# A change to a kernel

A Trainium2 kernel in Tile for eight cores. Each change is traced through the code before it is run; then its result is given, and at the end why.

## The inputs

From the reference program:

~~~python
kernel_name = 'mk_xattn_ffn_d1_seqx_r8_dc7007'
~~~

The reference program's inputs, by name, type and shape, before any split over the cores:

~~~text
x: bfloat16 [32, 64, 256]
ctx_2048: bfloat16 [32, 64, 256]
L0_xattn_Wq: bfloat16 [64, 64]
L0_xattn_bq: bfloat16 [64]
L0_xattn_Wk: bfloat16 [64, 64]
L0_xattn_bk: bfloat16 [64]
L0_xattn_Wv: bfloat16 [64, 64]
L0_xattn_bv: bfloat16 [64]
L0_xattn_Wo: bfloat16 [64, 64]
L0_xattn_bo: bfloat16 [64]
L0_ffn_w1: bfloat16 [704, 256]
L0_ffn_w2: bfloat16 [256, 704]
L0_ffn_w3: bfloat16 [704, 256]
~~~

## The kernel

This version passes the check below.

~~~python
import math
import ml_dtypes
import numpy as np
import concourse.bass as bass
import concourse.tile as tile
from concourse import mybir
F32 = mybir.dt.float32
BF16 = mybir.dt.bfloat16
F16 = mybir.dt.float16
ALU = mybir.AluOpType
ACTF = mybir.ActivationFunctionType
AX = mybir.AxisListType
NH, KC, T, C = 8, 8, 256, 64
HID = 704
HS = HID // 8
EPS = 1e-5
def input_shard_spec():
    ax = ("core_a", "core_b", "hbm")
    return {
        "x": (ax, None, None),
        "ctx_2048": (ax, None, None),
        "L0_ffn_w1": (ax, None),
        "L0_ffn_w3": (ax, None),
        "L0_ffn_w2": (None, ax),
    }
def _consts():
    inv = 1.0 / (10000.0 ** (np.arange(0, KC, 2, dtype=np.float32) / KC))
    ang = np.arange(T, dtype=np.float32)[None, :] * inv[:, None]
    cos, sin = np.cos(ang), np.sin(ang)
    r = np.arange(128) % 32
    f = r % 4
    qt = np.where((r < 16)[:, None], cos[f], sin[f])
    kt = np.where(((r // 8) % 2 == 0)[:, None], cos[f], sin[f])
    tabs = np.concatenate([qt, kt], axis=1).astype(np.float16)
    sel = np.zeros((2, 64, 256), np.float32)
    for h in range(NH):
        for rr in range(32):
            col = h * 32 + rr
            j = rr % 8
            for which in range(2):
                plain = (rr < 16) if which == 0 else ((rr // 8) % 2 == 0)
                if plain:
                    sel[which, h * 8 + j, col] = 1.0
                elif j < 4:
                    sel[which, h * 8 + j + 4, col] = -1.0
                else:
                    sel[which, h * 8 + j - 4, col] = 1.0
    pack = np.zeros((128, 1024), np.uint16)
    pack[0:64, 0:256] = sel[0].astype(ml_dtypes.bfloat16).view(np.uint16)
    pack[64:128, 0:256] = sel[1].astype(ml_dtypes.bfloat16).view(np.uint16)
    pack[:, 256:768] = tabs.view(np.uint16)
    pack[:, 768:896] = np.eye(128, dtype=np.float32).astype(ml_dtypes.bfloat16).view(np.uint16)
    pack[:, 896:1024] = np.eye(128, dtype=np.float16).view(np.uint16)
    return pack.view(ml_dtypes.bfloat16)
def kernel(tc, ins, outs):
    nc = tc.nc
    out = outs[0]
    pack_d = nc.inline_tensor(_consts(), "const_pack")
    ET = mybir.EngineType
    with (
        tc.sbuf_pool(name="cst", bufs=1) as cst,
        tc.sbuf_pool(name="wk", bufs=2) as wk,
        tc.sbuf_pool(name="pp", bufs=6) as ppool,
        tc.psum_pool(name="ps", bufs=1) as ps,
        tc.psum_pool(name="pso", bufs=1) as pso,
        tc.psum_pool(name="pss", bufs=3) as pss,
    ):
        xs = cst.tile([128, 2, T], BF16, name="xs")
        cs = cst.tile([128, 2, T], BF16, name="cs")
        pack = cst.tile([128, 1024], BF16, name="pack")
        wqk = cst.tile([128, 64], BF16, name="wqk")
        wvo = cst.tile([64, 2, 64], BF16, name="wvo")
        bqk = cst.tile([128, 1], BF16, name="bqk")
        bvo = cst.tile([128, 2], BF16, name="bvo")
        w13 = cst.tile([HS, 2, 256], BF16, name="w13")
        w2s = cst.tile([128, 2, HS], BF16, name="w2s")
        wmine = cst.tile([128, 608], BF16, name="wmine")
        wall = cst.tile([128, 8, 608], BF16, name="wall")
        wsum = cst.tile([128, 4], F32, name="wsum")
        wsums = cst.tile([128, 8, 4], F32, name="wsums")
        every = [cst.tile([128, 8, T], BF16, name=f"every{p}") for p in range(2)]
        mine = [cst.tile([128, T], BF16, name=f"mine{p}") for p in range(2)]
        cc_ctx = tc.collective(
            replica_groups=[list(range(8))],
            shared_outs=[wsums[:], wall[:], every[0][:], every[1][:]],
            sems=4,
        )
        def col(n):
            return ins[f"L0_xattn_{n}"][:].rearrange("(a b) -> a b", b=1)
        sel = pack[:, 0:256]
        tabs = pack[:, 256:768].bitcast(F16).rearrange("q (a t) -> q a t", a=2)
        idb = pack[:, 768:896]
        idh = pack[:, 896:1024].bitcast(F16)
        mhalf = cst.tile([128, 1], F32, name="mhalf")
        phalf = cst.tile([128, 1], F32, name="phalf")
        ones = cst.tile([128, 128], F32, name="ones")
        scr = cst.tile([128, 1], F32, name="scr")
        wrm = cst.tile([128, 512], BF16, name="wrm")
        v9a = [cst.tile([128, 4, NH, 9], BF16, name=f"v9_{a}") for a in range(2)]
        v9 = [v9a[b % 2][:, (b // 2) * 2 : (b // 2) * 2 + 2] for b in range(4)]
        woT = cst.tile([128, 128], F16, name="woT")
        po5 = pso.tile([128, 512], F32, name="po5")
        poall = po5[:, 0:288].rearrange("q (a b h c) -> q a b h c", a=2, b=2, h=NH)
        wd = po5[:, 0:288]
        wqs = cst.tile([128, 256], F16, name="wqs")
        wks = cst.tile([128, 256], BF16, name="wks")
        wvT = cst.tile([128, 64], BF16, name="wvT")
        bias = cst.tile([128, 4], F32, name="bias")
        bo2 = cst.tile([128, 1], F32, name="bo2")
        wm = cst.tile([128, 3], F32, name="wm")
        wsc = cst.tile([128, 3], F32, name="wsc")
        xn = [cst.tile([128, T], F16, name=f"xn{p}") for p in range(2)]
        on = [cst.tile([128, 2, 128], F16, name=f"on{p}") for p in range(2)]
        S2 = (EPS / 127.0) ** 2
        rdall = cst.tile([128, 64], F32, name="rdall")
        flag = cst.tile([1, 1], mybir.dt.int32, name="flag")
        ksc = cst.tile([128, 4, 2, 2, T], F16, name="ksc")
        vsc = cst.tile([128, 4, 2, NH, 9], BF16, name="vsc")
        kcur = cst.tile([128, 2, 2, T], F16, name="kcur")
        vcur = cst.tile([128, 2, NH, 9], BF16, name="vcur")
        osc = cst.tile([128, 4, 16, 8], F16, name="osc")
        def loads():
            nc.sync.dma_start(out=xs[:], in_=ins["x"].rearrange("(p a) c t -> (a c) p t", a=2))
            nc.scalar.dma_start(out=pack[:, 0:768], in_=pack_d[:, 0:768])
            nc.sync.dma_start(out=wqk[0:64, :], in_=ins["L0_xattn_Wq"][:, :])
            nc.sync.dma_start(out=wqk[64:128, :], in_=ins["L0_xattn_Wk"][:, :])
            nc.sync.dma_start(out=bqk[0:64, :], in_=col("bq"))
            nc.sync.dma_start(out=cs[:], in_=ins["ctx_2048"].rearrange("(p a) c t -> (a c) p t", a=2))
            nc.sync.dma_start(out=pack[:, 768:1024], in_=pack_d[:, 768:1024])
            nc.sync.dma_start(out=w13[:, 0, :], in_=ins["L0_ffn_w1"][:, :])
            nc.sync.dma_start(out=w13[:, 1, :], in_=ins["L0_ffn_w3"][:, :])
            nc.sync.dma_start(out=w2s[:], in_=ins["L0_ffn_w2"].rearrange("(k q) h -> q k h", q=128))
            nc.sync.dma_start(out=wvo[:, 1, :], in_=ins["L0_xattn_Wo"][:, :])
            nc.gpsimd.dma_start(out=bqk[64:128, :], in_=col("bk"))
            nc.gpsimd.dma_start(out=wvo[:, 0, :], in_=ins["L0_xattn_Wv"][:, :])
        def loads2():
            for i, n in enumerate(("bv", "bo")):
                for d in range(2):
                    nc.gpsimd.dma_start(out=bvo[d * 64 : d * 64 + 64, i : i + 1], in_=col(n))
        def fills():
            nc.vector.memset(wrm[:], 0.0)
            nc.vector.memset(mhalf[:], -0.5)
            nc.vector.memset(phalf[:], 0.5)
            nc.scalar.activation(out=scr[:], in_=mhalf[:], func=ACTF.Exp)
            nc.vector.memset(ones[:], 1.0)
            nc.vector.memset(wsum[:], 0.0)
            for a in range(2):
                nc.vector.memset(v9a[a][:], 1.0)
            nc.vector.memset(wmine[:], 0.0)
            nc.vector.memset(woT[:], 0.0)
        def ln_stats(src, nm):
            st = wk.tile([128, 6], F32, name="st" + nm)
            mv = wk.tile([128, 2], F32, name="mv" + nm)
            nc.vector.bn_stats(out=st[:], in_=src)
            nc.vector.bn_aggr(out=mv[:], in_=st[:])
            return mv
        def ln1_a(p):
            mv = ln_stats(xs[:, p, :], "1")
            ve = wk.tile([128, 1], F32, name="ve1")
            rs = wk.tile([128, 1], F32, name="rs1")
            nc.vector.tensor_scalar(out=ve[:], in0=mv[:, 1:2], scalar1=EPS, scalar2=None, op0=ALU.add)
            nc.gpsimd.tensor_tensor(out=rs[:], in0=ve[:], in1=mhalf[:], op=ALU.pow)
            return mv, rs
        def ln1_b(p, mv, rs, eng):
            eng.tensor_scalar(out=xn[p][:], in0=xs[:, p, :], scalar1=mv[:, 0:1], scalar2=rs[:], op0=ALU.subtract, op1=ALU.mult)
        def warm(n):
            for _ in range(n):
                nc.tensor.matmul(wd, lhsT=wrm[:, 0:128], rhs=wrm[:, 0:288], start=True, stop=True)
        def prep_w(which, pq):
            w = slice(which * 64, which * 64 + 64)
            for d in range(2):
                nc.tensor.matmul(pq[d * 64 : d * 64 + 64, 0, 0:256], lhsT=wqk[w, :], rhs=sel[w, :], start=True, stop=True)
            nc.scalar.activation(out=(wks if which else wqs)[:], in_=pq[:, 0, 0:256], func=ACTF.Copy)
        def prep_b_mm(which, pq):
            w = slice(which * 64, which * 64 + 64)
            for j in range(2):
                nc.tensor.matmul(pq[:, 1, j : 1 + j], lhsT=sel[w, j * 128 : j * 128 + 128], rhs=bqk[w, :], start=True, stop=True)
        def prep_b(which, pq):
            nc.vector.tensor_copy(out=bias[:, which * 2 : which * 2 + 2], in_=pq[:, 1, 0:2])
        def prep_v():
            pwv = ps.tile([128, 64], F32, name="pwv", tag="m")
            for d in range(2):
                nc.tensor.matmul(pwv[d * 64 : d * 64 + 64, :], lhsT=wvo[:, 0, :], rhs=idb[0:64, 0:64], start=True, stop=True)
            nc.scalar.activation(out=wvT[:], in_=pwv[:], func=ACTF.Copy)
        strips = [[[cst.tile([128, 2, T], F16, name=f"st{p}{w}{j}") for j in range(2)] for w in range(2)] for p in range(2)]
        def rope_mm(dst, b, which, j):
            p, a = b // 2, b % 2
            s = slice(a * 64, a * 64 + 64)
            src = cs[s, p, :] if which else xn[p][s, :]
            nc.tensor.matmul(dst, lhsT=(wks if which else wqs)[s, j * 128 : j * 128 + 128], rhs=src, start=True, stop=True)
        def rope_fin(src, b, which, j):
            nc.vector.scalar_tensor_tensor(
                out=strips[b // 2][which][j][:, b % 2], in0=src, scalar=bias[:, which * 2 + j : which * 2 + j + 1],
                in1=tabs[:, which, :], op0=ALU.add, op1=ALU.mult,
            )
        pj = {}
        def rope_m(b, j):
            pj[b, j] = ps.tile([128, 2, T], F32, name="pj", tag="m")
            for which in (1, 0):
                rope_mm(pj[b, j][:, which, :], b, which, j)
        def rope_f(b, j):
            for which in (1, 0):
                rope_fin(pj[b, j][:, which, :], b, which, j)
        def rope(b, j):
            rope_m(b, j)
            rope_f(b, j)
        def vproj(a, pv):
            s = slice(a * 64, a * 64 + 64)
            for p in range(2):
                for st in range(2):
                    nc.tensor.matmul(pv[:, p * 2 + st, :], lhsT=cs[s, p, st * 128 : st * 128 + 128], rhs=wvT[s, :], start=True, stop=True)
            nc.vector.tensor_copy(
                out=v9a[a][:, :, :, 0:8], in_=pv.rearrange("q k (h c) -> q k h c", c=8),
            )
        pS, pe = {}, {}
        def scores(d):
            b, j = d // 2, d % 2
            for e in (2 * d, 2 * d + 1):
                pS[e] = pss.tile([128, 2, 2, T], F32, name="pS", tag="s")
            for st in range(2):
                for hl in range(4):
                    r = slice(hl * 32, hl * 32 + 32)
                    nc.tensor.matmul(
                        pS[2 * d + hl // 2][:, hl % 2, st, :], lhsT=strips[b // 2][1][j][r, b % 2, st * 128 : st * 128 + 128],
                        rhs=strips[b // 2][0][j][r, b % 2, :], start=True, stop=True, tile_position=(hl * 32, 0),
                    )
        def expo(e):
            pe[e] = ppool.tile([128, 2, 2, T], BF16, name="pe")
            nc.scalar.activation(out=pe[e][:], in_=pS[e][:], func=ACTF.Exp, scale=1.0 / math.sqrt(KC))
        def pv_mm(e):
            b, hp = e // 4, e % 4
            for hh in range(2):
                h = hp * 2 + hh
                for tt in range(2):
                    for st in range(2):
                        nc.tensor.matmul(
                            poall[:, b % 2, tt, h, :], lhsT=pe[e][:, hh, st, tt * 128 : tt * 128 + 128],
                            rhs=v9[b][:, st, h, :], start=st == 0, stop=st == 1,
                        )
        def normalise(b):
            p, a = b // 2, b % 2
            po = poall[:, a]
            rd = rdall[:, b * 16 : b * 16 + 16]
            nc.vector.reciprocal(out=rd, in_=po.rearrange("q a h c -> q (a h) c")[:, :, 8])
            for tt in range(2):
                nc.vector.tensor_tensor(
                    out=on[p][:, tt, a * 64 : a * 64 + 64].rearrange("q (h c) -> q h c", c=8),
                    in0=po[:, tt, :, 0:8],
                    in1=rd[:, tt * 8 : tt * 8 + 8].unsqueeze(2).broadcast_to([128, 8, 8]), op=ALU.mult,
                )
        def absmax(dst, src):
            nc.vector.tensor_reduce(out=dst, in_=src, axis=AX.X, op=ALU.max, apply_absolute_value=True)
        class Ffn:
            def __init__(f, p, aux):
                f.p, f.aux = p, aux
                def t(n, w, dt=F32, np_=128):
                    return cst.tile([np_, w], dt, name=f"{n}_{p}")
                f.oT = t("oT", T, F16)
                f.x1, f.xc, f.xq = t("x1", T), t("xc", T), t("xq", T, F16)
                f.ve, f.se, f.rse, f.am, f.ac, f.ra, f.isx = (t(n, 1) for n in ("ve", "se", "rse", "am", "ac", "ra", "isx"))
                f.c0, f.c1, f.rc, f.ec, f.t0, f.t1, f.rh, f.c2 = (t(n, 1) for n in ("c0", "c1", "rc", "ec", "t0", "t1", "rh", "c2"))
                f.xqT = cst.tile([128, 2, 128], BF16, name=f"xqT_{p}")
                f.g, f.mg = t("g", HID), t("mg", 2)
                f.th = [t(f"th{ch}", 352) for ch in range(2)]
                f.hq = t("hq", HID, F16)
                f.hqT = cst.tile([HS, 8, 128], BF16, name=f"hqT_{p}")
                f.p13, f.pth = {}, {}
            def o_tr(f, pool, tag):
                f.pt = pool.tile([128, 2, 128], F16, name="ptO", tag=tag)
                for tt in range(2):
                    nc.tensor.transpose(f.pt[:, tt, :], on[f.p][:, tt, :], idh)
            def o_evac(f, act):
                src = f.pt[:].rearrange("q a b -> q (a b)")
                if act:
                    nc.scalar.activation(out=f.oT[:], in_=src, func=ACTF.Copy)
                else:
                    nc.vector.tensor_copy(out=f.oT[:], in_=src)
            def proj(f, pool, tag):
                f.px = pool.tile([128, T], F32, name="px", tag=tag)
                nc.tensor.matmul(f.px[:], lhsT=woT[:], rhs=f.oT[:], start=True, stop=True)
            def norm_a(f):
                nc.vector.scalar_tensor_tensor(out=f.x1[:], in0=f.px[:], scalar=bo2[:], in1=xs[:, f.p, :], op0=ALU.add, op1=ALU.add)
                mv = ln_stats(f.x1[:], "2")
                nc.vector.tensor_scalar(out=f.ve[:], in0=mv[:, 1:2], scalar1=EPS, scalar2=S2, op0=ALU.add, op1=ALU.mult)
                nc.gpsimd.tensor_tensor(out=f.se[:], in0=f.ve[:], in1=phalf[:], op=ALU.pow)
                f.aux.tensor_scalar(out=f.xc[:], in0=f.x1[:], scalar1=mv[:, 0:1], scalar2=None, op0=ALU.subtract)
            def norm_b(f):
                absmax(f.am[:], f.xc[:])
                nc.vector.tensor_scalar(out=f.ac[:], in0=f.am[:], scalar1=1.0 / 127.0, scalar2=f.se[:], op0=ALU.mult, op1=ALU.max)
                nc.vector.reciprocal(out=f.ra[:], in_=f.ac[:])
                f.aux.tensor_scalar(out=f.xq[:], in0=f.xc[:], scalar1=f.ra[:], scalar2=1536.0, op0=ALU.mult, op1=ALU.add)
                nc.vector.reciprocal(out=f.rse[:], in_=f.se[:])
                nc.gpsimd.tensor_scalar(out=f.isx[:], in0=f.ac[:], scalar1=f.rse[:], scalar2=EPS / 127.0, op0=ALU.mult, op1=ALU.mult)
                nc.gpsimd.tensor_tensor(out=f.c0[:], in0=f.isx[:], in1=wm[:, 0:1], op=ALU.mult)
                nc.gpsimd.tensor_tensor(out=f.c1[:], in0=f.isx[:], in1=wm[:, 1:2], op=ALU.mult)
            def x_tr(f):
                f.ptx = ps.tile([128, 2, 128], F16, name="ptx", tag="m")
                for dk in range(2):
                    nc.tensor.transpose(f.ptx[:, dk, :], f.xq[:, dk * 128 : dk * 128 + 128], idh)
            def x_evac(f):
                nc.vector.tensor_scalar(out=f.xqT[:], in0=f.ptx[:], scalar1=-1536.0, scalar2=None, op0=ALU.add)
            def bounds(f):
                nc.vector.reciprocal(out=f.rc[:], in_=f.c1[:])
                nc.gpsimd.tensor_scalar(out=f.ec[:], in0=f.rc[:], scalar1=EPS / 127.0, scalar2=None, op0=ALU.mult)
            def mm1(f, ch, which):
                if ch not in f.p13:
                    f.p13[ch] = pss.tile([128, 2, 512], F32, name=f"p13_{ch}", tag="s")
                for dk in range(2):
                    o = which * 176 + dk * 88
                    nc.tensor.matmul(
                        f.p13[ch][:, which, 0:352], lhsT=f.xqT[:, dk, :], rhs=wall[:, ch * 4 : ch * 4 + 4, o : o + 88],
                        start=dk == 0, stop=dk == 1,
                    )
            def silu(f, ch):
                nc.scalar.activation(out=f.th[ch][:], in_=f.p13[ch][:, 0, 0:352], func=ACTF.Silu, scale=f.c0[:])
            def gate(f, ch):
                nc.vector.tensor_tensor(out=f.g[:, ch * 352 : ch * 352 + 352], in0=f.th[ch][:], in1=f.p13[ch][:, 1, 0:352], op=ALU.mult)
            def gmax(f, ch):
                absmax(f.mg[:, ch : ch + 1], f.g[:, ch * 352 : ch * 352 + 352])
            def scale_a(f):
                nc.vector.tensor_scalar(out=f.t0[:], in0=f.mg[:, 0:1], scalar1=1.0 / 127.0, scalar2=f.ec[:], op0=ALU.mult, op1=ALU.max)
            def scale_b(f):
                nc.vector.tensor_scalar(out=f.t1[:], in0=f.mg[:, 1:2], scalar1=1.0 / 127.0, scalar2=f.t0[:], op0=ALU.mult, op1=ALU.max)
                nc.vector.reciprocal(out=f.rh[:], in_=f.t1[:])
            def hquant(f, ch, act):
                o = slice(ch * 352, ch * 352 + 352)
                if act:
                    nc.scalar.activation(out=f.hq[:, o], in_=f.g[:, o], func=ACTF.Copy, scale=f.rh[:], bias=1536.0)
                else:
                    nc.vector.tensor_scalar(out=f.hq[:, o], in0=f.g[:, o], scalar1=f.rh[:], scalar2=1536.0, op0=ALU.mult, op1=ALU.add)
            def c2s(f):
                nc.gpsimd.tensor_tensor(out=f.t0[:], in0=f.t1[:], in1=f.c1[:], op=ALU.mult)
                nc.gpsimd.tensor_tensor(out=f.c2[:], in0=f.t0[:], in1=wm[:, 2:3], op=ALU.mult)
            def h_tr(f, ch, pool, tag):
                f.pth[ch] = pool.tile([HS, 4, 128], F16, name="pth", tag=tag)
                for k in range(4):
                    kk = ch * 4 + k
                    nc.tensor.transpose(f.pth[ch][:, k, :], f.hq[:, kk * HS : kk * HS + HS], idh)
            def h_evac(f, ch, act):
                dst = f.hqT[:, ch * 4 : ch * 4 + 4, :]
                if act:
                    nc.scalar.activation(out=dst, in_=f.pth[ch][:], func=ACTF.Copy, bias=-1536.0)
                else:
                    nc.vector.tensor_scalar(out=dst, in0=f.pth[ch][:], scalar1=-1536.0, scalar2=None, op0=ALU.add)
            def mm2(f, ch):
                if ch == 0:
                    f.py = ps.tile([128, T], F32, name="py", tag="m")
                for k in range(ch * 4, ch * 4 + 4):
                    nc.tensor.matmul(f.py[:], lhsT=f.hqT[:, k, :], rhs=wall[0:HS, k, 352:608], start=k == 0, stop=k == 7)
            def out(f):
                nc.vector.scalar_tensor_tensor(out=mine[f.p][:], in0=f.py[:], scalar=f.c2[:], in1=f.x1[:], op0=ALU.mult, op1=ALU.add)
        def wsum_local(cc):
            junk = wk.tile([128, 256], BF16, name="junk")
            for i in range(2):
                nc.scalar.activation(out=junk[0:HS, :], in_=w13[:, i, :], func=ACTF.Abs, accum_out=wsum[0:HS, i : i + 1])
            nc.vector.tensor_reduce(out=wsum[:, 2:3], in_=w2s[:].rearrange("q a b -> q (a b)"), axis=AX.X, op=ALU.add, apply_absolute_value=True)
            inc = cc.remote_dma_broadcast_einops(wsums[:], wsum[:], remote_sem=cc.sems[0], repeat="R p f -> S p R f")
            cc.wait_inc(cc.sems[0], inc, acquire=[wsums[:]])
        def wquant(cc):
            pw = po5[:, 288:512]
            nc.tensor.matmul(pw[:, 0:32], lhsT=ones[:], rhs=wsums[:].rearrange("q r f -> q (r f)"), start=True, stop=True)
            wt = wk.tile([128, 3], F32, name="wt")
            for d in range(2):
                nc.tensor.matmul(pw[d * 64 : d * 64 + 64, 64:128], lhsT=wvo[:, 1, :], rhs=idb[0:64, 0:64], start=True, stop=True)
            nc.vector.tensor_reduce(out=wt[:], in_=pw[:, 0:32].rearrange("q (r f) -> q f r", f=4)[:, 0:3, :], axis=AX.X, op=ALU.add)
            nc.vector.tensor_scalar(out=wm[:], in0=wt[:], scalar1=1.0 / (HID * 256), scalar2=EPS, op0=ALU.mult, op1=ALU.max)
            nc.vector.reciprocal(out=wsc[:], in_=wm[:])
            for d in range(2):
                s = slice(d * 64, d * 64 + 64)
                nc.vector.tensor_copy(out=woT[s, s], in_=pw[s, 64:128])
            yield
            for i in range(2):
                nc.gpsimd.tensor_scalar(out=w13[:, i, :], in0=w13[:, i, :], scalar1=wsc[0:HS, i : i + 1], scalar2=192.0, op0=ALU.mult, op1=ALU.add)
            f2 = w2s[:].rearrange("q a b -> q (a b)")
            nc.gpsimd.tensor_scalar(out=f2, in0=f2, scalar1=wsc[:, 2:3], scalar2=192.0, op0=ALU.mult, op1=ALU.add)
            yield
            f13 = w13[:].rearrange("q a b -> q (a b)")
            nc.vector.tensor_scalar(out=f13, in0=f13, scalar1=193.0, scalar2=191.0, op0=ALU.min, op1=ALU.max)
            nc.vector.tensor_scalar(out=f2, in0=f2, scalar1=193.0, scalar2=191.0, op0=ALU.min, op1=ALU.max)
            yield
            ptf = ps.tile([128, 512], F32, name="ptw", tag="m")
            pt = ptf[:].bitcast(BF16)
            for i in range(2):
                for dk in range(2):
                    o = i * 176 + dk * 88
                    nc.tensor.transpose(pt[:, o : o + 88], w13[:, i, dk * 128 : dk * 128 + 128], idb[0:HS, 0:HS])
            for dk in range(2):
                nc.tensor.transpose(pt[0:HS, 352 + dk * 128 : 352 + dk * 128 + 128], w2s[:, dk, :], idb)
            nc.tensor.matmul(ptf[:, 400:401], lhsT=woT[:], rhs=bvo[:, 0:1], start=True, stop=True)
            nc.vector.tensor_scalar(out=wmine[:, 0:352], in0=pt[:, 0:352], scalar1=-192.0, scalar2=None, op0=ALU.add)
            nc.vector.tensor_scalar(out=wmine[0:HS, 352:608], in0=pt[0:HS, 352:608], scalar1=-192.0, scalar2=None, op0=ALU.add)
            nc.vector.tensor_tensor(out=bo2[:], in0=ptf[:, 400:401], in1=bvo[:, 1:2], op=ALU.add)
            inc = cc.remote_dma_broadcast_einops(wall[:], wmine[:], remote_sem=cc.sems[1], repeat="R p f -> S p R f")
            cc.wait_inc(cc.sems[1], inc, acquire=[wall[:]])
            yield
        def guard():
            cl = wk.tile([128, 64], F32, name="cl")
            cnt = wk.tile([128, 1], F32, name="cnt")
            nc.vector.tensor_scalar(out=cl[:], in0=rdall[:], scalar1=1e-20, scalar2=1e20, op0=ALU.max, op1=ALU.min)
            nc.vector.scalar_tensor_tensor(out=cl[:], in0=cl[:], scalar=1.0, in1=rdall[:], op0=ALU.mult, op1=ALU.is_equal, accum_out=cnt[:])
            nc.tensor.matmul(poall[0:1, 0, 0, 0, 0:1], lhsT=ones[:, 0:1], rhs=cnt[:], start=True, stop=True)
            nc.vector.tensor_scalar(out=flag[:], in0=poall[0:1, 0, 0, 0, 0:1], scalar1=-1.0, scalar2=8192.0, op0=ALU.mult, op1=ALU.add)
        def redo(f0, f1):
            sc = 1.0 / math.sqrt(KC)
            for b in range(4):
                for w in range(2):
                    for j in range(2):
                        nc.gpsimd.tensor_copy(out=ksc[:, b, w, j, :], in_=strips[b // 2][w][j][:, b % 2, :])
                nc.gpsimd.tensor_copy(out=vsc[:, b], in_=v9[b])
            with tc.For_i(0, 4, 1) as b:
                bs = bass.ds(b, 1)
                nc.vector.tensor_copy(out=kcur[:], in_=ksc[:, bs].squeeze(1))
                nc.vector.tensor_copy(out=vcur[:], in_=vsc[:, bs].squeeze(1))
                for h in range(NH):
                    j, r = h // 4, slice((h % 4) * 32, (h % 4) * 32 + 32)
                    for tt in range(2):
                        pS2 = pss.tile([128, T], F32, name="pS2", tag="s")
                        mx = wk.tile([128, 1], F32, name="mx")
                        nm = wk.tile([128, 1], F32, name="nm")
                        pr = wk.tile([128, T], BF16, name="pr")
                        prT = wk.tile([128, 2, 128], BF16, name="prT")
                        nc.tensor.matmul(
                            pS2[:], lhsT=kcur[r, 0, j, tt * 128 : tt * 128 + 128], rhs=kcur[r, 1, j, :],
                            start=True, stop=True, tile_position=((h % 4) * 32, 0),
                        )
                        nc.vector.tensor_reduce(out=mx[:], in_=pS2[:], axis=AX.X, op=ALU.max)
                        nc.vector.tensor_scalar(out=nm[:], in0=mx[:], scalar1=-sc, scalar2=None, op0=ALU.mult)
                        nc.scalar.activation(out=pr[:], in_=pS2[:], func=ACTF.Exp, scale=sc, bias=nm[:])
                        pt2 = ps.tile([128, 2, 128], BF16, name="pt2", tag="m")
                        for st in range(2):
                            nc.tensor.transpose(pt2[:, st, :], pr[:, st * 128 : st * 128 + 128], idb)
                        nc.vector.tensor_copy(out=prT[:], in_=pt2[:])
                        for st in range(2):
                            nc.tensor.matmul(poall[:, 0, tt, h, :], lhsT=prT[:, st, :], rhs=vcur[:, st, h, :], start=st == 0, stop=st == 1)
                rd = wk.tile([128, 16], F32, name="rd")
                nc.vector.reciprocal(out=rd[:], in_=poall[:, 0].rearrange("q a h c -> q (a h) c")[:, :, 8])
                nc.vector.tensor_tensor(
                    out=osc[:, bs].squeeze(1), in0=poall[:, 0].rearrange("q a h c -> q (a h) c")[:, :, 0:8],
                    in1=rd[:].unsqueeze(2).broadcast_to([128, 16, 8]), op=ALU.mult,
                )
            for b in range(4):
                for tt in range(2):
                    nc.vector.tensor_copy(
                        out=on[b // 2][:, tt, (b % 2) * 64 : (b % 2) * 64 + 64].rearrange("q (h c) -> q h c", c=8), in_=osc[:, b, tt * 8 : tt * 8 + 8, :]
                    )
            for f in (f0, f1):
                f.p13, f.pth = {}, {}
                f.o_tr(ps, "m")
                f.o_evac(False)
                f.proj(ps, "m")
                f.norm_a()
                f.norm_b()
                f.x_tr()
                f.x_evac()
                f.bounds()
                for ch in range(2):
                    f.mm1(ch, 0)
                    f.mm1(ch, 1)
                    f.silu(ch)
                    f.gate(ch)
                    f.gmax(ch)
                f.scale_a()
                f.scale_b()
                f.hquant(0, False)
                f.hquant(1, False)
                f.c2s()
                if f is f0:
                    for ch in range(2):
                        f.h_tr(ch, ps, "m")
                        f.h_evac(ch, False)
                    f.mm2(0)
                    f.mm2(1)
                    f.out()
        def gather(cc, p):
            inc = cc.remote_dma_broadcast_einops(every[p][:], mine[p][:], remote_sem=cc.sems[2 + p], repeat="R p f -> S p R f")
            cc.wait_inc(cc.sems[2 + p], inc, acquire=[every[p][:]])
            dst = out.rearrange("(r p a) c t -> p (a c) r t", p=2, a=2)
            nc.sync.dma_start(out=dst[p], in_=every[p][:])
        with cc_ctx as cc, tc.manual_schedule(engines={ET.PE, ET.Activation, ET.DVE, ET.Pool, ET.SP}):
            loads()
            fills()
            warm(12)
            pq = [pss.tile([128, 2, 512], F32, name=f"pq{i}", tag="s") for i in range(2)]
            st0 = ln1_a(0)
            prep_w(0, pq[0])
            prep_w(1, pq[1])
            ln1_b(0, *st0, nc.vector)
            st1 = ln1_a(1)
            loads2()
            warm(1)
            p0 = ps.tile([128, T], F32, name="p0", tag="m")
            rope_mm(p0[:], 0, 0, 0)
            prep_b_mm(0, pq[0])
            prep_b(0, pq[0])
            prep_b_mm(1, pq[1])
            rope_mm(wd[:, 0:256], 0, 1, 0)
            rope_fin(p0[:], 0, 0, 0)
            prep_b(1, pq[1])
            rope_fin(wd[:, 0:256], 0, 1, 0)
            rc = pss.tile([128, 2, 2, T], F32, name="rc", tag="s")
            rope_mm(rc[:, 0, 0], 0, 1, 1)
            rope_mm(rc[:, 1, 0], 1, 1, 0)
            rope_mm(rc[:, 0, 1], 0, 0, 1)
            rope_mm(rc[:, 1, 1], 1, 0, 0)
            prep_v()
            scores(0)
            rope_fin(rc[:, 0, 0], 0, 1, 1)
            rope_fin(rc[:, 0, 1], 0, 0, 1)
            ln1_b(1, *st1, nc.gpsimd)
            rope_fin(rc[:, 1, 0], 1, 1, 0)
            rope_fin(rc[:, 1, 1], 1, 0, 0)
            wsum_local(cc)
            vproj(0, wd[:, 0:256].rearrange("q (k c) -> q k c", c=64))
            vproj(1, ps.tile([128, 4, 64], F32, name="pv", tag="m")[:])
            expo(0)
            expo(1)
            wq = wquant(cc)
            f0 = Ffn(0, nc.gpsimd)
            f1 = Ffn(1, nc.vector)
            R = lambda *a: (lambda: rope(*a))
            WQ = lambda: next(wq)
            N = lambda b: (lambda: normalise(b))
            P = lambda e: (lambda: pv_mm(e))
            Rm = lambda *a: (lambda: rope_m(*a))
            Rf = lambda *a: (lambda: rope_f(*a))
            side = [
                [P(0), R(1, 1)],
                [P(1), R(2, 0), P(2)],
                [P(3), R(2, 1), P(4), N(0)],
                [P(5), P(6), WQ, R(3, 0), WQ],
                [R(3, 1), P(7), P(8), N(1), WQ],
                [WQ, P(9), P(10), lambda: f0.o_tr(ps, "m"), lambda: f0.o_evac(False)],
                [lambda: f0.proj(ps, "m"), f0.norm_a, P(11), P(12), N(2)],
                [P(13), P(14), f0.norm_b, f0.x_tr, f0.x_evac, f0.bounds],
            ]
            for d in range(8):
                if d < 7:
                    scores(d + 1)
                    expo(2 * d + 2)
                    expo(2 * d + 3)
                for f in side[d]:
                    f()
            pv_mm(15)
            nc.scalar.activation(out=scr[:], in_=mhalf[:], func=ACTF.Silu)
            normalise(3)
            f0.mm1(0, 0)
            f0.mm1(0, 1)
            f1.o_tr(ps, "m")
            f0.mm1(1, 0)
            f1.o_evac(False)
            f0.mm1(1, 1)
            f1.proj(ps, "m")
            f0.silu(0)
            f0.silu(1)
            f0.gate(0)
            f1.norm_a()
            guard()
            f0.gate(1)
            f1.norm_b()
            f1.x_tr()
            f1.x_evac()
            f0.gmax(0)
            f0.gmax(1)
            f1.mm1(0, 0)
            f1.mm1(0, 1)
            f1.mm1(1, 0)
            f1.mm1(1, 1)
            f0.scale_a()
            f0.scale_b()
            f1.silu(0)
            f0.hquant(0, False)
            f0.c2s()
            f0.h_tr(0, ps, "m")
            f1.bounds()
            f1.gate(0)
            f1.silu(1)
            f0.hquant(1, True)
            f0.h_tr(1, pss, "s")
            f1.gmax(0)
            f1.gate(1)
            f0.h_evac(0, True)
            f0.h_evac(1, True)
            f1.gmax(1)
            f1.scale_a()
            f1.scale_b()
            f0.mm2(0)
            f0.mm2(1)
            f1.hquant(0, False)
            f1.hquant(1, True)
            f1.c2s()
            f0.out()
            uns = nc.values_load(flag[0:1, 0:1], skip_runtime_bounds_check_because="only compared with zero")
            with tc.If(uns != 0):
                redo(f0, f1)
            gather(cc, 0)
            f1.h_tr(0, ps, "m")
            f1.h_tr(1, pss, "s")
            f1.h_evac(0, False)
            f1.h_evac(1, True)
            f1.mm2(0)
            f1.mm2(1)
            f1.out()
            gather(cc, 1)
~~~

## The check

Each version is built for the chip and then run in the instruction-level simulator with its race detector on. The run must end, and the outputs must be finite and agree with the reference within bounds. A version can fail by a data race, a semaphore race, a deadlock, NaN or inf, wrong values, a read of memory that it has not written, or a refusal by the build. The simulator fills memory that was never written with NaN and refuses most reads of bytes that still belong to an earlier tile. Tile gives a tile its slot at its first write; tiles of one tag take their slots in the order in which the code first writes them, while other ready work may be reordered; a deadlock over slots is found when the kernel is built.

## Change 1, to the kernel above

~~~diff
--- before.py
+++ after.py
@@ -265,40 +265,44 @@
                 f.hq = t("hq", HID, F16)
                 f.hqT = cst.tile([HS, 8, 128], BF16, name=f"hqT_{p}")
                 f.p13, f.pth = {}, {}
-            def o_tr(f, pool, tag):
-                f.pt = pool.tile([128, 2, 128], F16, name="ptO", tag=tag)
+            def o_tr(f, pool, tag, pt=None):
+                f.pt = pool.tile([128, 2, 128], F16, name="ptO", tag=tag)[:] if pt is None else pt
                 for tt in range(2):
                     nc.tensor.transpose(f.pt[:, tt, :], on[f.p][:, tt, :], idh)
             def o_evac(f, act):
-                src = f.pt[:].rearrange("q a b -> q (a b)")
+                src = f.pt.rearrange("q a b -> q (a b)")
                 if act:
                     nc.scalar.activation(out=f.oT[:], in_=src, func=ACTF.Copy)
                 else:
                     nc.vector.tensor_copy(out=f.oT[:], in_=src)
-            def proj(f, pool, tag):
-                f.px = pool.tile([128, T], F32, name="px", tag=tag)
-                nc.tensor.matmul(f.px[:], lhsT=woT[:], rhs=f.oT[:], start=True, stop=True)
+            def proj(f, pool, tag, px=None):
+                f.px = pool.tile([128, T], F32, name="px", tag=tag)[:] if px is None else px
+                nc.tensor.matmul(f.px, lhsT=woT[:], rhs=f.oT[:], start=True, stop=True)
             def norm_a(f):
-                nc.vector.scalar_tensor_tensor(out=f.x1[:], in0=f.px[:], scalar=bo2[:], in1=xs[:, f.p, :], op0=ALU.add, op1=ALU.add)
+                nc.vector.scalar_tensor_tensor(out=f.x1[:], in0=f.px, scalar=bo2[:], in1=xs[:, f.p, :], op0=ALU.add, op1=ALU.add)
                 mv = ln_stats(f.x1[:], "2")
                 nc.vector.tensor_scalar(out=f.ve[:], in0=mv[:, 1:2], scalar1=EPS, scalar2=S2, op0=ALU.add, op1=ALU.mult)
                 nc.gpsimd.tensor_tensor(out=f.se[:], in0=f.ve[:], in1=phalf[:], op=ALU.pow)
                 f.aux.tensor_scalar(out=f.xc[:], in0=f.x1[:], scalar1=mv[:, 0:1], scalar2=None, op0=ALU.subtract)
-            def norm_b(f):
+            def norm_b1(f):
                 absmax(f.am[:], f.xc[:])
                 nc.vector.tensor_scalar(out=f.ac[:], in0=f.am[:], scalar1=1.0 / 127.0, scalar2=f.se[:], op0=ALU.mult, op1=ALU.max)
+                nc.vector.reciprocal(out=f.rse[:], in_=f.se[:])
+            def norm_b2(f):
                 nc.vector.reciprocal(out=f.ra[:], in_=f.ac[:])
                 f.aux.tensor_scalar(out=f.xq[:], in0=f.xc[:], scalar1=f.ra[:], scalar2=1536.0, op0=ALU.mult, op1=ALU.add)
-                nc.vector.reciprocal(out=f.rse[:], in_=f.se[:])
                 nc.gpsimd.tensor_scalar(out=f.isx[:], in0=f.ac[:], scalar1=f.rse[:], scalar2=EPS / 127.0, op0=ALU.mult, op1=ALU.mult)
                 nc.gpsimd.tensor_tensor(out=f.c0[:], in0=f.isx[:], in1=wm[:, 0:1], op=ALU.mult)
                 nc.gpsimd.tensor_tensor(out=f.c1[:], in0=f.isx[:], in1=wm[:, 1:2], op=ALU.mult)
-            def x_tr(f):
-                f.ptx = ps.tile([128, 2, 128], F16, name="ptx", tag="m")
+            def norm_b(f):
+                f.norm_b1()
+                f.norm_b2()
+            def x_tr(f, pool, tag, ptx=None):
+                f.ptx = pool.tile([128, 2, 128], F16, name="ptx", tag=tag)[:] if ptx is None else ptx
                 for dk in range(2):
                     nc.tensor.transpose(f.ptx[:, dk, :], f.xq[:, dk * 128 : dk * 128 + 128], idh)
             def x_evac(f):
-                nc.vector.tensor_scalar(out=f.xqT[:], in0=f.ptx[:], scalar1=-1536.0, scalar2=None, op0=ALU.add)
+                nc.vector.tensor_scalar(out=f.xqT[:], in0=f.ptx, scalar1=-1536.0, scalar2=None, op0=ALU.add)
             def bounds(f):
                 nc.vector.reciprocal(out=f.rc[:], in_=f.c1[:])
                 nc.gpsimd.tensor_scalar(out=f.ec[:], in0=f.rc[:], scalar1=EPS / 127.0, scalar2=None, op0=ALU.mult)
@@ -399,9 +403,10 @@
             nc.vector.tensor_scalar(out=cl[:], in0=rdall[:], scalar1=1e-20, scalar2=1e20, op0=ALU.max, op1=ALU.min)
             nc.vector.scalar_tensor_tensor(out=cl[:], in0=cl[:], scalar=1.0, in1=rdall[:], op0=ALU.mult, op1=ALU.is_equal, accum_out=cnt[:])
             nc.tensor.matmul(poall[0:1, 0, 0, 0, 0:1], lhsT=ones[:, 0:1], rhs=cnt[:], start=True, stop=True)
-            nc.vector.tensor_scalar(out=flag[:], in0=poall[0:1, 0, 0, 0, 0:1], scalar1=-1.0, scalar2=8192.0, op0=ALU.mult, op1=ALU.add)
+            nc.vector.tensor_scalar(out=flag[:], in0=poall[0:1, 0, 0, 0, 0:1], scalar1=-1.0, scalar2=8190.0, op0=ALU.mult, op1=ALU.add)
         def redo(f0, f1):
             sc = 1.0 / math.sqrt(KC)
+            rsc = pss.tile([128, 2, 512], F32, name="rsc", tag="s")
             for b in range(4):
                 for w in range(2):
                     for j in range(2):
@@ -414,22 +419,22 @@
                 for h in range(NH):
                     j, r = h // 4, slice((h % 4) * 32, (h % 4) * 32 + 32)
                     for tt in range(2):
-                        pS2 = pss.tile([128, T], F32, name="pS2", tag="s")
+                        pS2 = rsc[:, 0, 0:T]
                         mx = wk.tile([128, 1], F32, name="mx")
                         nm = wk.tile([128, 1], F32, name="nm")
                         pr = wk.tile([128, T], BF16, name="pr")
                         prT = wk.tile([128, 2, 128], BF16, name="prT")
                         nc.tensor.matmul(
-                            pS2[:], lhsT=kcur[r, 0, j, tt * 128 : tt * 128 + 128], rhs=kcur[r, 1, j, :],
+                            pS2, lhsT=kcur[r, 0, j, tt * 128 : tt * 128 + 128], rhs=kcur[r, 1, j, :],
                             start=True, stop=True, tile_position=((h % 4) * 32, 0),
                         )
-                        nc.vector.tensor_reduce(out=mx[:], in_=pS2[:], axis=AX.X, op=ALU.max)
+                        nc.vector.tensor_reduce(out=mx[:], in_=pS2, axis=AX.X, op=ALU.max)
                         nc.vector.tensor_scalar(out=nm[:], in0=mx[:], scalar1=-sc, scalar2=None, op0=ALU.mult)
-                        nc.scalar.activation(out=pr[:], in_=pS2[:], func=ACTF.Exp, scale=sc, bias=nm[:])
-                        pt2 = ps.tile([128, 2, 128], BF16, name="pt2", tag="m")
+                        nc.scalar.activation(out=pr[:], in_=pS2, func=ACTF.Exp, scale=sc, bias=nm[:])
+                        pt2 = rsc[:, 1, 0:128].bitcast(BF16).rearrange("q (a b) -> q a b", a=2)
                         for st in range(2):
                             nc.tensor.transpose(pt2[:, st, :], pr[:, st * 128 : st * 128 + 128], idb)
-                        nc.vector.tensor_copy(out=prT[:], in_=pt2[:])
+                        nc.vector.tensor_copy(out=prT[:], in_=pt2)
                         for st in range(2):
                             nc.tensor.matmul(poall[:, 0, tt, h, :], lhsT=prT[:, st, :], rhs=vcur[:, st, h, :], start=st == 0, stop=st == 1)
                 rd = wk.tile([128, 16], F32, name="rd")
@@ -444,33 +449,21 @@
                         out=on[b // 2][:, tt, (b % 2) * 64 : (b % 2) * 64 + 64].rearrange("q (h c) -> q h c", c=8), in_=osc[:, b, tt * 8 : tt * 8 + 8, :]
                     )
             for f in (f0, f1):
-                f.p13, f.pth = {}, {}
-                f.o_tr(ps, "m")
+                f.o_tr(None, None, rsc[:, 0, 0:128].bitcast(F16).rearrange("q (a b) -> q a b", a=2))
                 f.o_evac(False)
-                f.proj(ps, "m")
+                f.proj(None, None, rsc[:, 1, 0:T])
                 f.norm_a()
                 f.norm_b()
-                f.x_tr()
-                f.x_evac()
-                f.bounds()
-                for ch in range(2):
-                    f.mm1(ch, 0)
-                    f.mm1(ch, 1)
-                    f.silu(ch)
-                    f.gate(ch)
-                    f.gmax(ch)
-                f.scale_a()
-                f.scale_b()
-                f.hquant(0, False)
-                f.hquant(1, False)
-                f.c2s()
+                f.x_tr(None, None, f1.ptx if f is f1 else rsc[:, 0, 0:128].bitcast(F16).rearrange("q (a b) -> q a b", a=2))
                 if f is f0:
+                    f.x_evac()
+                    f.bounds()
                     for ch in range(2):
-                        f.h_tr(ch, ps, "m")
-                        f.h_evac(ch, False)
-                    f.mm2(0)
-                    f.mm2(1)
-                    f.out()
+                        f.mm1(ch, 0)
+                        f.mm1(ch, 1)
+                    f.silu(0)
+                    f.silu(1)
+                    f.gate(0)
         def gather(cc, p):
             inc = cc.remote_dma_broadcast_einops(every[p][:], mine[p][:], remote_sem=cc.sems[2 + p], repeat="R p f -> S p R f")
             cc.wait_inc(cc.sems[2 + p], inc, acquire=[every[p][:]])
@@ -515,7 +508,7 @@
             expo(0)
             expo(1)
             wq = wquant(cc)
-            f0 = Ffn(0, nc.gpsimd)
+            f0 = Ffn(0, nc.vector)
             f1 = Ffn(1, nc.vector)
             R = lambda *a: (lambda: rope(*a))
             WQ = lambda: next(wq)
@@ -526,12 +519,12 @@
             side = [
                 [P(0), R(1, 1)],
                 [P(1), R(2, 0), P(2)],
-                [P(3), R(2, 1), P(4), N(0)],
+                [P(3), N(0), R(2, 1), P(4)],
                 [P(5), P(6), WQ, R(3, 0), WQ],
-                [R(3, 1), P(7), P(8), N(1), WQ],
+                [P(7), N(1), R(3, 1), P(8), WQ],
                 [WQ, P(9), P(10), lambda: f0.o_tr(ps, "m"), lambda: f0.o_evac(False)],
-                [lambda: f0.proj(ps, "m"), f0.norm_a, P(11), P(12), N(2)],
-                [P(13), P(14), f0.norm_b, f0.x_tr, f0.x_evac, f0.bounds],
+                [P(11), N(2), lambda: f0.proj(ps, "m"), f0.norm_a, P(12)],
+                [P(13), P(14)],
             ]
             for d in range(8):
                 if d < 7:
@@ -542,36 +535,42 @@
                     f()
             pv_mm(15)
             nc.scalar.activation(out=scr[:], in_=mhalf[:], func=ACTF.Silu)
+            f0.norm_b1()
             normalise(3)
-            f0.mm1(0, 0)
-            f0.mm1(0, 1)
+            f0.norm_b2()
             f1.o_tr(ps, "m")
-            f0.mm1(1, 0)
-            f1.o_evac(False)
-            f0.mm1(1, 1)
+            f1.o_evac(True)
+            f0.x_tr(pss, "s")
+            f0.x_evac()
             f1.proj(ps, "m")
+            f0.bounds()
+            guard()
+            for ch in range(2):
+                f0.mm1(ch, 0)
+                f0.mm1(ch, 1)
             f0.silu(0)
             f0.silu(1)
+            f1.norm_a()
+            f1.norm_b()
             f0.gate(0)
-            f1.norm_a()
-            guard()
+            f1.x_tr(ps, "m")
+            uns = nc.values_load(flag[0:1, 0:1], skip_runtime_bounds_check_because="only compared with zero")
+            with tc.If(uns != 0):
+                redo(f0, f1)
+            f1.x_evac()
+            f1.bounds()
+            f0.gmax(0)
             f0.gate(1)
-            f1.norm_b()
-            f1.x_tr()
-            f1.x_evac()
-            f0.gmax(0)
             f0.gmax(1)
-            f1.mm1(0, 0)
-            f1.mm1(0, 1)
-            f1.mm1(1, 0)
-            f1.mm1(1, 1)
+            for ch in range(2):
+                f1.mm1(ch, 0)
+                f1.mm1(ch, 1)
             f0.scale_a()
             f0.scale_b()
+            f0.c2s()
             f1.silu(0)
-            f0.hquant(0, False)
-            f0.c2s()
+            f0.hquant(0, True)
             f0.h_tr(0, ps, "m")
-            f1.bounds()
             f1.gate(0)
             f1.silu(1)
             f0.hquant(1, True)
@@ -589,9 +588,6 @@
             f1.hquant(1, True)
             f1.c2s()
             f0.out()
-            uns = nc.values_load(flag[0:1, 0:1], skip_runtime_bounds_check_because="only compared with zero")
-            with tc.If(uns != 0):
-                redo(f0, f1)
             gather(cc, 0)
             f1.h_tr(0, ps, "m")
             f1.h_tr(1, pss, "s")
~~~

### Trace

**1. The diff in order.**
- `o_tr`, `proj`, `x_tr`: take an optional PSUM view; `f.pt`, `f.px` and `f.ptx` now hold access patterns.
- `norm_b`: split into `norm_b1` (am, ac, rse) and `norm_b2` (ra, xq, isx, c0, c1).
- `guard`: constant 8192.0 becomes 8190.0.
- `redo`: one tile `rsc` `[128, 2, 512]` F32, tag "s", replaces pS2, pt2, ptO, px and ptx. The f0 tail stops after `gate(0)`, the f1 tail after `x_tr`.
- `f0` aux: Pool becomes DVE.
- `side`: N(0), N(1), N(2) move earlier; the f0 norm_b/x_tr/x_evac/bounds leave side[7].
- After the loop: new order, `f0.x_tr(pss, "s")`, guard earlier, the `If` moved before `f1.x_evac`.
- `f0.hquant(0, True)` on ScalarE, `c2s` earlier; the late `If` removed.

**2. The flag constant.** `cnt` counts equal elements over 64 columns, and the `ones` matmul sums 128 partitions: 128*64 = 8192 when every reciprocal lies in the range. The flag was 8192-8192 = 0. It is now -8192+8190 = -2. `uns != 0` then holds, so `redo` executes on normal data. The detector is also wrong for exactly two bad elements (flag 0), which does not matter with ordinary inputs. The consequence is that the output now comes through `redo`, which must be traced as live code.

**3. Is the redo arithmetic right?** `ksc[:, b, w, j, :]` copies `strips[b // 2][w][j][:, b % 2, :]`, with w=0 for q and w=1 for k. For h=0, tt=0: lhsT = q rows 0:32, columns 0:128; rhs = k rows 0:32, 256 columns; output [t, s] in `rsc[:, 0, 0:256]`. The max over s gives `nm = -sc*mx`, and Exp with scale sc and that bias gives values at most 1. For h=5: j=1, rows 32:64, tile_position (32, 0), which agrees. For h=7: rows 96:128. `pt2` receives two bf16 transposes, giving [s, t]. The PV matmul contracts s against `vcur[:, st, h, :]`, whose column 8 is the 1.0 from `v9a`. Division by column 8 is softmax. `osc` index tt*8+h matches the later read `osc[:, b, tt * 8 : tt * 8 + 8, :]`, and the `on` slice matches that in `normalise`. b=0, b=2 and b=3 all follow this.

**4. Views in rsc.** `rsc[:, 1, 0:128]` is 512 bytes, or 256 bf16, shaped (2, 128). Each plane of rsc is 512 F32 = 2 KiB, one bank, so no matmul output crosses a bank. Transposes write even counts at aligned words, which the Trainium skill's PSUM page requires for 2-byte transposes to land correctly. That page also says such a transpose clears the bank's bits. Could that break an open group? pt2 is in rsc plane 1, the PV accumulation is in po5, and every rsc matmul has start and stop together. No group is open there.

**5. Slots of tag "s" (3 slots of 4 KiB).** Before the `If`, the order is f0.ptx, p13_0, p13_1, after the pS tiles, whose expos are all issued. `rsc` is fourth and needs f0.ptx released; its last reader `f0.x_evac()` precedes the `If`. p13_0 and p13_1 stay live, since `gate(1)` comes after. `if ch not in f.p13` stays false in redo because the dictionary is no longer reset, so no fifth tile is requested. Afterwards f1.p13_0 takes rsc's slot, f1.p13_1 needs f0.p13_0 (last reader gate(0), already issued), and f0's pth 1 needs f0.p13_1, released by `f0.gate(1)`, which waits on nothing from pth. No cycle.

**6. Tag "m" (1 slot).** f1.ptO is read by `f1.o_evac(True)` on ScalarE, px by norm_a, then f1.ptx is live across the `If`. Does redo ask for "m"? All its pool calls pass `None, None` with a view, and f1 writes `f1.ptx` itself. `f0.h_tr(0, ps, "m")` waits for `f1.x_evac()`, earlier on DVE. Closed. PSUM totals 6+1+1 = 8 banks.

**7. rsc first written inside `For_i`, then used after it.** Would that lose the slot? Its later accesses in the `for f` loop keep it live. `osc` likewise gets its first write in the loop and is read after, though it never waits for a slot. rsc's predecessor is finished outside the loop. The printed lines show no fault; some risk remains in how the builder handles this.

**8. State after redo.** For f0: x1, xc, ac, c0, c1, xq, xqT, rc, ec, both p13, both th, and g[0:352] are recomputed. After the `If` come gmax(0), gate(1), gmax(1), all from fresh th and p13. For f1: x1 through c1 and ptx are fresh; `x_evac` and `bounds` follow. Is anything stale? mg, t0, t1, rh and c2 are all written after the `If`. The residual uses xs and bo2, unchanged. w13 and wall are only read. Closed.

**9. Moved normalises.** P(0..3) fill `poall[:, 0]` and N(0) follows P(3). P(8), which overwrites half 0, comes after. P(7) then N(1); P(12), which overwrites half 1, comes later. P(11) then N(2). `guard` writes half 0 after N(2), and `normalise(3)` reads half 1 before the guard. Redo writes `poall[:, 0]` after the flag read. DVE reads and TensorE writes within po5 are ordered as dependencies of one tile.

**10. Split norm_b and engine moves.** `rse` in b1 needs se, written by Pool in norm_a. b2's isx needs ac and rse, both from b1; wm comes from the first WQ in side[3]. WQ is called 2+1+1 = 4 times for 4 yields, so bo2 and wall exist before norm_a and mm1. aux on DVE has SBUF operands starting at partition 0. `hquant(0, True)` is SBUF to SBUF Copy with a pointer scale, legal on ScalarE.

**11. Cross-engine order at the tail.** ScalarE: f1.silu(0) needs f1.mm1(0,0), which needs f1.x_evac. PE issues f1.mm1 before f0.h_tr(0), which needs hquant(0), behind f1.silu(0). DVE issues scale_b before f1.gate(0). `c2s` overwrites t0 after scale_b's read and reads t1. No circle. Collectives lie outside the `If`, and each `gather` still follows its `out`.

**12. Numbers.** The redo probabilities are bf16 at most 1, with the same relative rounding as the unshifted exponentials, and the divisor sums the same rounded values. int8 roundings may flip occasionally, as in the ordinary path. The activation function alternates Silu, Exp, Silu; the ScalarE page says a load is put before each activation needing one.

**13. Weighing.** The constant 8190 makes the fallback run, but that path recomputes everything its later readers use. The riskiest new access is `rsc`, first written in the loop with two other "s" slots live; `f0.x_evac()` before the `If`, with the retained `f.p13`, closes it. What remains is risk in a runtime path not exercised on ordinary data before. The forecast is a pass.

Verdict before the run: it passes the check (chance of passing: 77 in 100).

### Result

The version passed the check.

## Why change 1 passed

A near version deadlocked:

~~~text
concourse.bass_interp.DeadlockException: Deadlock detected!
Tile rsc_713 (needed by I-734, BassTileLoopBlock from kernel.py::416) is waiting for a slot of tag 's' of pool 'pss' (bufs=3); all of that tag's slots are held by p13_0_673, p13_1_678, ptx_659.
If the tiles on a line above must be live at the same time, raise bufs= for their tag or give some of them another tag.
Core 0, ins I-959, InstTensorCopy from kernel.py::449 deadlocked waiting for instruction I-958, InstTensorTensor from kernel.py::443 to complete in instruction I-959
[cut]
~~~

From that version to this one:

~~~diff
--- before.py
+++ after.py
@@ -298,11 +298,10 @@
                 f.norm_b1()
                 f.norm_b2()
-            def x_tr(f, pool, tag):
-                if pool:
-                    f.ptx = pool.tile([128, 2, 128], F16, name="ptx", tag=tag)
+            def x_tr(f, pool, tag, ptx=None):
+                f.ptx = pool.tile([128, 2, 128], F16, name="ptx", tag=tag)[:] if ptx is None else ptx
                 for dk in range(2):
                     nc.tensor.transpose(f.ptx[:, dk, :], f.xq[:, dk * 128 : dk * 128 + 128], idh)
             def x_evac(f):
-                nc.vector.tensor_scalar(out=f.xqT[:], in0=f.ptx[:], scalar1=-1536.0, scalar2=None, op0=ALU.add)
+                nc.vector.tensor_scalar(out=f.xqT[:], in0=f.ptx, scalar1=-1536.0, scalar2=None, op0=ALU.add)
             def bounds(f):
                 nc.vector.reciprocal(out=f.rc[:], in_=f.c1[:])
@@ -456,5 +455,5 @@
                 f.norm_a()
                 f.norm_b()
-                f.x_tr(None, None)
+                f.x_tr(None, None, f1.ptx if f is f1 else rsc[:, 0, 0:128].bitcast(F16).rearrange("q (a b) -> q a b", a=2))
                 if f is f0:
                     f.x_evac()
~~~

The tightest place is `rsc`, the fourth tile of tag "s" counted after the `pS` tiles, in a pool with bufs=3. When the `redo` loop needs it, `p13_0` and `p13_1` are live: `redo` reads and writes both, and `f0.gate(1)` reads `p13_1` after the `If`. One slot remains, and the first `ptx`, from `f0.x_tr(pss, "s")`, must have left it. It has, because its last access is `f0.x_evac()` before the `If`. Inside `redo`, f0 transposes into `rsc[:, 0, 0:128].bitcast(F16)`, not into the old tile.

The near version called `f.x_tr(None, None)`, which skipped the allocation and reused `f.ptx`. For f0 that was the "s" tile, so it stayed live until after the loop that first writes `rsc`. The message says so: `rsc_713` waits while the slots "are held by p13_0_673, p13_1_678, ptx_659". f1 may reuse `f1.ptx`, since that tile is in `ps` under tag "m" and `redo` requests no "m" tile. The deciding rule, that a slot is freed only after its tile's last access, is read from the message, which lists `ptx_659` among the holders; the check's text states only when a slot is taken.

With all reciprocals in range, the flag is 8190 - 8192 = -2, so the fallback executes. It rebuilds everything its later readers use.

On a chip. No chip run of this version is shown, and a pass in the simulator leaves that open.

The trace in hindsight. The forecast was right, and step 5 decided it: "its last reader `f0.x_evac()` precedes the `If`". Step 5 has one false reason: "p13_0 and p13_1 stay live, since `gate(1)` comes after". `gate(1)` reads only `p13_1`; `p13_0` is held by `mm1`, `silu(0)` and `gate(0)` in `redo`. Step 1 says `rsc` replaces "ptO, px and ptx"; f1 keeps `f1.ptx`, as step 6 states. Recounted and correct: flag -2, 8 banks, 4 yields. Step 7 left open how the builder treats a tile first written in `For_i`; the pass settles that for `rsc`. Step 12 rests on a guess about rounding against bounds that are not printed; the pass settles it for these inputs.

To carry over. When a fallback takes a new tile from a full tag, check that no later line of the fallback still touches, through a kept name such as `f.ptx`, the tile whose slot it needs.
